# Multi-head attention, then two quantized convolutions with batch normalization

A Trainium2 kernel in Tile, and a series of changes to it. Each change is traced through the code, then its result is given.

The kernel walks `units`, one per image, head and query half. In unit `u` it computes scores, while unit `u - 1` is shifted by its maximum and exponentiated and unit `u - 2` is multiplied with the values; the first convolution of the first `NWIN` images runs in Winograd form between these steps. TensorE keeps program order through `manual_schedule`; other ready work may be reordered, and the framework derives every wait from tile accesses and slot releases. Scores, and before them the weights `w_sb`, share three slots of pool `sp`, and PSUM is split into `ps_s`, `ps_o` and `ps_m` with two slots each. Batch statistics are collected per half image in `stats`, merged with a small remainder in `few`, and turned into a scale and a bias for the second convolution and for the output.

## The inputs

The reference program's inputs, by name, type and shape:

~~~text
x: float32 [16, 128, 32, 32]
L0_conv_w_qkv: float32 [1536, 128]
L0_conv_b_qkv: float32 [1536]
L0_conv_w_out: float32 [128, 512]
L0_conv_b_out: float32 [128]
L1_conv_w1: float32 [128, 128, 3, 3]
L1_conv_w2: float32 [128, 128, 3, 3]
L1_conv_gamma1: float32 [128]
L1_conv_beta1: float32 [128]
L1_conv_gamma2: float32 [128]
L1_conv_beta2: float32 [128]
~~~

## The kernel

This version passes the check below.

~~~python
from contextlib import ExitStack
import concourse.bass as bass
import concourse.tile as tile
from concourse import bass_isa, mybir
from concourse.bass import ts
from concourse.masks import make_identity
from concourse._compat import with_exitstack
F32 = mybir.dt.float32
BF16 = mybir.dt.bfloat16
AF = mybir.ActivationFunctionType
ALU = mybir.AluOpType
AX = mybir.AxisListType
PSUM = bass.MemoryType.PSUM
NH = 4
A_LEVELS = 15.0
W_LEVELS = 7.0
BN_EPS = 1e-5
ALPHA_EPS = 1e-12
MAGIC = 12582912.0
@with_exitstack
def attention_then_quantized_convs(
    ctx: ExitStack,
    tc: tile.TileContext,
    x: bass.AP,
    wqkv: bass.AP,
    bqkv: bass.AP,
    woT: bass.AP,
    bo: bass.AP,
    cw1: bass.AP,
    cw2: bass.AP,
    bnp: bass.AP,
    out: bass.AP,
):
    nc = tc.nc
    B, C, N = x.shape
    P = 128
    assert C == P
    HALF = 512
    NHF = N // HALF
    NCH = N // P
    NPR = NCH // 2
    QCH = HALF // P
    VW = 132
    W = 32
    H = N // W
    NTAP = 9
    RPH = HALF // W
    RSPLIT = RPH + 1
    qscale = float(C) ** -0.5
    const = ctx.enter_context(tc.tile_pool(name="const", bufs=1))
    xres = ctx.enter_context(tc.tile_pool(name="xres", bufs=1))
    A_sb = const.tile([P, NH, P], F32, name="A_sb")
    M_sb = const.tile([P, NH, P], F32, name="M_sb")
    u_sb = const.tile([P, NH], F32, name="u_sb")
    bo2 = const.tile([P, 1], F32, name="bo2")
    bnp_sb = const.tile([P, 4], F32, name="bnp_sb")
    wq = [const.tile([P, NTAP, P], BF16, name=f"wq{n}") for n in range(2)]
    s2 = [const.tile([P, 1], F32, name=f"s2_{n}") for n in range(2)]
    sg = [const.tile([P, 1], F32, name=f"sg{n}") for n in range(2)]
    be = [const.tile([P, 1], F32, name=f"be{n}") for n in range(2)]
    vaug = [const.tile([P, NCH, VW], F32, name=f"vaug{i}") for i in range(2)]
    for t in vaug:
        nc.gpsimd.memset(t[:, :, P : P + 1], 1.0)
    ident = const.tile([P, P], F32, name="ident")
    make_identity(nc, ident)
    NDIR = 2
    NWIN = B - NDIR
    def new_pad(pool, i):
        t = pool.tile([P, H + 2, W + 2], BF16, name=f"pad{i}")
        nc.gpsimd.memset(t, 0.0)
        return t
    pads = [new_pad(const, i) for i in range(NDIR)]
    TH, TW = H // 2, W // 2
    NT = TH * TW
    EVEN = TW + 1
    wpad = const.tile([P, H + 2, W + 4], BF16, name="wpad")
    nc.gpsimd.memset(wpad, 0.0)
    U = const.tile([P, 4, 4, P], BF16, name="U")
    stats = [
        const.tile([P, B * NHF, nc.vector.BN_STATS_DIM], F32, name=f"stats{n}") for n in range(2)
    ]
    RFIRST = 8
    LROWS = 4
    few = [const.tile([P, 9], F32, name=f"few{n}") for n in range(2)]
    xt = [xres.tile([P, N], F32, name=f"x{b}") for b in range(B)]
    dram = ctx.enter_context(tc.tile_pool(name="dram", bufs=1, space=bass.MemoryType.DRAM))
    y_dram = [dram.tile([P, N], F32, name=f"y_dram{b}") for b in range(NWIN)]
    sp = ctx.enter_context(tc.tile_pool(name="s", bufs=3))
    ps_s = ctx.enter_context(tc.tile_pool(name="ps_s", bufs=2, space=PSUM))
    ps_o = ctx.enter_context(tc.tile_pool(name="ps_o", bufs=2, space=PSUM))
    ps_m = ctx.enter_context(tc.tile_pool(name="ps_m", bufs=2, space=PSUM))
    def quantize(pool, pad, src, scale, bias, r0=0, rows=H, tag="qt"):
        t = pool.tile([P, rows * W], F32, tag=tag, name="qt")
        nc.scalar.activation(t, src[:, r0 * W : (r0 + rows) * W], AF.Relu, bias=bias, scale=scale)
        nc.vector.tensor_scalar(t, t, A_LEVELS, MAGIC, ALU.min, ALU.add)
        nc.vector.tensor_scalar(
            pad[:, 1 + r0 : 1 + r0 + rows, 1 : W + 1],
            t.rearrange("p (h w) -> p h w", w=W),
            MAGIC,
            None,
            ALU.subtract,
        )
    def conv(pos, n, pad, y, halves=range(NHF)):
        last = B * NHF - 1
        for k in (pos * NHF + hf for hf in halves):
            top = k % NHF * RPH
            groups = [(0, RPH - LROWS, last), (RPH - LROWS, RPH, last + 1)]
            if k < last:
                groups = [(0, RPH, k)]
            for lo, hi, g in groups:
                pool, tag = ((ps_s, "s"), (ps_m, "mm"), (ps_o, "o"))[g % 3]
                ps = pool.tile([P, (hi - lo) * W], F32, tag=tag, name=f"psc{n}_{g}")
                mid = RFIRST if n == 1 and k == 0 else hi
                for r0, r1 in ((lo, mid), (mid, hi)):
                    for tap in range(NTAP if r0 < r1 else 0):
                        dy, dx = divmod(tap, 3)
                        nc.tensor.matmul(
                            ps[:, (r0 - lo) * W : (r1 - lo) * W].rearrange("p (h w) -> p h w", w=W),
                            lhsT=wq[n][:, tap, :],
                            rhs=pad[:, top + dy + r0 : top + dy + r1, dx : dx + W],
                            start=(tap == 0),
                            stop=(tap == NTAP - 1),
                        )
                nc.vector.bn_stats(few[n][:, 3:9] if g > last else stats[n][:, g, :], ps)
                nc.scalar.copy(y[:, (top + lo) * W : (top + hi) * W], ps)
    in_order = ctx.enter_context(ExitStack())
    in_order.enter_context(tc.manual_schedule(engines={mybir.EngineType.PE}))
    with ExitStack() as ph:
        pool = lambda name, bufs, **kw: ph.enter_context(tc.tile_pool(name=name, bufs=bufs, **kw))
        qp = pool("q", 4)
        mp = pool("m", 2)
        accp = pool("acc", 3)
        smp = pool("small", 4)
        wp = pool("wprep", 1)
        win = pool("win", 1)
        w_sb = sp.tile([P, NCH, HALF], F32, tag="s", name="w_sb").rearrange("p k n -> p (k n)")
        wqkv_sb = w_sb[:, 0 : NH * 3 * P].rearrange("p (h w i) -> p h w i", h=NH, w=3)
        wo_sb = w_sb[:, NH * 3 * P : NH * 4 * P].rearrange("p (h o) -> p h o", h=NH)
        bqkv_sb = wp.tile([P, NH, 3], F32, name="bqkv_sb")
        bo_sb = wp.tile([P, 1], F32, name="bo_sb")
        raws = [win.tile([P, NTAP, P], F32, tag=t, name=f"raw{t}") for t in ("T", "V")]
        nc.sync.dma_start(out=wqkv_sb[:, 0, 0:2, :], in_=wqkv[:, 0, 0:2, :])
        nc.scalar.dma_start(out=bqkv_sb, in_=bqkv)
        for f in range(NHF):
            nc.sync.dma_start(out=xt[0][:, ts(f, HALF)], in_=x[0][:, ts(f, HALF)])
        nc.scalar.dma_start(out=wqkv_sb[:, 0, 2, :], in_=wqkv[:, 0, 2, :])
        nc.scalar.dma_start(out=wo_sb, in_=woT)
        nc.scalar.dma_start(out=wqkv_sb[:, 1:NH], in_=wqkv[:, 1:NH])
        nc.scalar.dma_start(out=bo_sb, in_=bo)
        nc.scalar.dma_start(out=bnp_sb, in_=bnp)
        for b in range(1, B):
            nc.sync.dma_start(out=xt[b], in_=x[b])
            if b < 3:
                cw = (cw1, cw2)[b - 1]
                nc.sync.dma_start(out=raws[b - 1], in_=cw)
        def behind(f):
            return lambda *a, **kw: tc.keep_in_program_order(f(*a, **kw))
        vtt, vts = behind(nc.vector.tensor_tensor), behind(nc.vector.tensor_scalar)
        vbn, sact, scp = (
            behind(f) for f in (nc.vector.bn_stats, nc.scalar.activation, nc.scalar.copy)
        )
        def fold_qk(h):
            ps = ps_m.tile([P, P + 1], F32, tag="mm", name=f"psA{h}")
            wk = wqkv_sb[:, h, 1, :]
            nc.tensor.matmul(ps[:, 0:P], lhsT=wqkv_sb[:, h, 0, :], rhs=wk, start=True, stop=True)
            nc.tensor.matmul(
                ps[:, P : P + 1], lhsT=wk, rhs=bqkv_sb[:, h, 0:1], start=True, stop=True
            )
            nc.vector.tensor_copy(A_sb[:, h, :], ps[:, 0:P])
            nc.vector.tensor_copy(u_sb[:, h : h + 1], ps[:, P : P + 1])
        def fold_vo(h):
            ps = ps_m.tile([P, P], F32, tag="mm", name=f"psM{h}")
            nc.tensor.matmul(
                ps, lhsT=wqkv_sb[:, h, 2, :], rhs=wo_sb[:, h, :], start=True, stop=True
            )
            nc.scalar.copy(M_sb[:, h, :], ps)
        def fold_bias():
            ps = ps_m.tile([P, 1], F32, tag="mm", name="psb")
            for h in range(NH):
                nc.tensor.matmul(
                    ps,
                    lhsT=wo_sb[:, h, :],
                    rhs=bqkv_sb[:, h, 2:3],
                    start=(h == 0),
                    stop=(h == NH - 1),
                )
            nc.vector.tensor_tensor(bo2, ps, bo_sb, ALU.add)
        def conv_weights(n, mult, wscale):
            raw = raws[n].rearrange("p t o -> p (t o)")
            pmax = wp.tile([P, 1], F32, name=f"pmax{n}")
            tc.keep_in_program_order(
                nc.vector.tensor_reduce(pmax, raw, AX.X, ALU.max, apply_absolute_value=True)
            )
            alpha = wp.tile([P, 1], F32, name=f"alpha{n}")
            nc.gpsimd.partition_all_reduce(alpha, pmax, P, bass_isa.ReduceOp.max)
            nc.vector.tensor_scalar(alpha, alpha, ALPHA_EPS, None, ALU.add)
            ralpha = wp.tile([P, 1], F32, name=f"ralpha{n}")
            nc.vector.reciprocal(ralpha, alpha)
            nc.vector.tensor_scalar(raw, raw, ralpha, 1.0, ALU.mult, ALU.min)
            nc.vector.tensor_scalar(raw, raw, -1.0, W_LEVELS, ALU.max, ALU.mult)
            nc.vector.tensor_scalar(raw, raw, MAGIC, None, ALU.add)
            nc.vector.tensor_scalar(
                wq[n].rearrange("p t o -> p (t o)"), raw, MAGIC, wscale, ALU.subtract, ALU.mult
            )
            s = wp.tile([P, 1], F32, name=f"s{n}")
            nc.vector.tensor_scalar(
                s, alpha, 1.0 / (A_LEVELS * W_LEVELS * wscale), None, ALU.mult
            )
            nc.vector.tensor_tensor(s2[n], s, s, ALU.mult)
            nc.vector.tensor_scalar(
                sg[n], bnp_sb[:, 2 * n : 2 * n + 1], s, mult, ALU.mult, ALU.mult
            )
            nc.vector.tensor_scalar(
                be[n], bnp_sb[:, 2 * n + 1 : 2 * n + 2], mult, None, ALU.mult
            )
        def winograd_weights():
            w = wq[0].rearrange("p (dy dx) o -> p dy dx o", dx=3)
            r = win.tile([P, 4, 3, P], F32, tag="T", name="wrow")
            t = win.tile([P, 4, P], F32, tag="cd", name="wsum")
            tt, tsc = nc.vector.tensor_tensor, nc.vector.tensor_scalar
            vtt(t[:, 0:3], w[:, 0], w[:, 2], ALU.add)
            tt(r[:, 1], t[:, 0:3], w[:, 1], ALU.add)
            tt(r[:, 2], t[:, 0:3], w[:, 1], ALU.subtract)
            tsc(r[:, 0], w[:, 0], 2.0, None, ALU.mult)
            tsc(r[:, 3], w[:, 2], -2.0, None, ALU.mult)
            rf = r.rearrange("p i dx o -> p (i dx) o")
            tsc(rf, rf, 0.25, None, ALU.mult)
            tt(t, r[:, :, 0], r[:, :, 2], ALU.add)
            tt(U[:, :, 1], t, r[:, :, 1], ALU.add)
            tt(U[:, :, 2], t, r[:, :, 1], ALU.subtract)
            tsc(U[:, :, 0], r[:, :, 0], 2.0, None, ALU.mult)
            tsc(U[:, :, 3], r[:, :, 2], -2.0, None, ALU.mult)
        wino = {}
        def win_quantize(b):
            t = win.tile([P, N], F32, tag="cd", name=f"wqt{b}")
            sact(t, xt[b], AF.Relu, scale=A_LEVELS)
            vts(t, t, A_LEVELS, MAGIC, ALU.min, ALU.add)
            dst = wpad[:, 1 : H + 1, :].rearrange("p h (e k) -> p h k e", e=2)[:, :, 0:TW, :]
            vts(
                dst, t.rearrange("p (h k e) -> p h k e", k=TW, e=2), MAGIC, None, ALU.subtract
            )
        def win_rows(b, i):
            if i == 0:
                wino["R"] = win.tile([P, 4, TH, 2 * EVEN], BF16, tag="R", name=f"R{b}")
            d = wpad[:, :, 0 : 2 * EVEN].rearrange("p (h e) c -> p e h c", e=2)
            d0, d1, d2, d3 = d[:, 0, 0:TH], d[:, 1, 0:TH], d[:, 0, 1:], d[:, 1, 1:]
            in0, in1, op = (
                (d0, d2, ALU.subtract), (d1, d2, ALU.add), (d2, d1, ALU.subtract), (d1, d3, ALU.subtract),
            )[i]
            vtt(wino["R"][:, i], in0, in1, op)
        def win_columns(b, j):
            if j == 0:
                wino["V"] = win.tile([P, 4, 4 * TH, TW], BF16, tag="V", name=f"V{b}")
            r = wino["R"].rearrange("p i h c -> p (i h) c")
            d1, d3 = r[:, :, 0:TW], r[:, :, 1 : TW + 1]
            d0, d2 = r[:, :, EVEN : EVEN + TW], r[:, :, EVEN + 1 : EVEN + 1 + TW]
            in0, in1, op = (
                (d0, d2, ALU.subtract), (d1, d2, ALU.add), (d2, d1, ALU.subtract), (d1, d3, ALU.subtract),
            )[j]
            vtt(wino["V"][:, j], in0, in1, op)
        WORDER = (1, 2, 0, 3)
        def win_products(b, g):
            jj, second = divmod(g, 2)
            if g == 0:
                wino["T"] = win.tile([P, 4, 2, NT], F32, tag="T", name=f"T{b}")
            j = WORDER[jj]
            ps = ps_m.tile([P, 2, NT], F32, tag="mm", name=f"psw_{b}_{g}")
            for k, i in enumerate((0, 3) if second else (1, 2)):
                nc.tensor.matmul(
                    ps[:, k, :],
                    lhsT=U[:, i, j, :],
                    rhs=wino["V"][:, j, ts(i, TH), :],
                    start=True,
                    stop=True,
                )
            T = wino["T"][:, jj]
            if second:
                vtt(T, ps, T, ALU.add)
            else:
                m1 = win.tile([P, NT], F32, tag="m1", name=f"wm1_{b}_{g}")
                scp(m1, ps[:, 0, :])
                vtt(T[:, 0], ps[:, 1, :], m1, ALU.add)
                vtt(T[:, 1], m1, ps[:, 1, :], ALU.subtract)
        def win_inverse(b, step):
            T = wino["T"]
            if step == 0:
                wino["cd"] = win.tile([P, 2, 2, NT], F32, tag="cd", name=f"wcd{b}")
                wino["y"] = win.tile([P, N], F32, tag="y", name=f"wy{b}")
            cd, y = wino["cd"], wino["y"]
            if step < 2:
                op = (ALU.add, ALU.subtract)[step]
                vtt(cd[:, step], T[:, 0], T[:, 1], op)
            elif step < 4:
                e = step - 2
                vtt(
                    y.rearrange("p (h a w e) -> p e a h w", a=2, w=TW, e=2)[:, e],
                    cd[:, e].rearrange("p a (h w) -> p a h w", w=TW),
                    T[:, 2 + e].rearrange("p a (h w) -> p a h w", w=TW),
                    ALU.add,
                )
            else:
                for hf in range(NHF):
                    vbn(stats[0][:, b * NHF + hf, :], y[:, ts(hf, HALF)])
                nc.sync.dma_start(out=y_dram[b], in_=y)
        def win_step(u, j):
            b, r = divmod(u - PER - LAG, PER)
            if not 0 <= b < NWIN:
                return
            if r == 0 and j == 3:
                win_quantize(b)
            elif r == 1:
                win_rows(b, j)
            elif r == 2:
                win_columns(b, j)
            elif 3 <= r < 7 and j % 2 == 1:
                win_products(b, 2 * (r - 3) + j // 2)
            elif r == 7:
                win_inverse(b, j)
                if j == 3:
                    win_inverse(b, 4)
        units = [(b, h, f) for b in range(B) for h in range(NH) for f in range(NHF)]
        st, mall, qt, acc = {}, {}, {}, {}
        def project_q(b, h, f):
            ps = ps_m.tile([P, HALF], F32, tag="mm", name=f"psq_{b}_{h}_{f}")
            nc.tensor.matmul(
                ps, lhsT=A_sb[:, h, :], rhs=xt[b][:, ts(f, HALF)], start=True, stop=True
            )
            q = qp.tile([P, HALF], F32, tag="q", name=f"q_{b}_{h}_{f}")
            nc.vector.tensor_scalar(q, ps, u_sb[:, h : h + 1], qscale, ALU.add, ALU.mult)
            qt[b, h, f] = q
        def project_v(b, h, f):
            ps = ps_m.tile([P, QCH, P], F32, tag="mm", name=f"psv_{b}_{h}_{f}")
            for i in range(QCH):
                nc.tensor.matmul(
                    ps[:, i, :],
                    lhsT=xt[b][:, ts(QCH * f + i, P)],
                    rhs=M_sb[:, h, :],
                    start=True,
                    stop=True,
                )
            nc.scalar.copy(vaug[h % 2][:, QCH * f : QCH * (f + 1), 0:P], ps)
        run = {}
        def scores(u, j):
            b, h, f = units[u]
            if j == 0:
                st[u] = sp.tile([P, NCH, HALF], F32, tag="s", name=f"s_{u}")
            ps = ps_s.tile([P, 2, HALF], F32, tag="s", name=f"pss_{u}_{j}")
            for i in range(2):
                nc.tensor.matmul(
                    ps[:, i, :],
                    lhsT=xt[b][:, ts(2 * j + i, P)],
                    rhs=qt[b, h, f],
                    start=True,
                    stop=True,
                )
            nc.scalar.copy(st[u][:, 2 * j : 2 * j + 2, :], ps)
            if j == 1:
                run[u] = mp.tile([P, 2, HALF], F32, tag="run", name=f"run_{u}")
                nc.vector.tensor_tensor(run[u], ps, st[u][:, 0:2, :], ALU.max)
            elif j > 1:
                nc.vector.tensor_tensor(run[u], ps, run[u], ALU.max)
            if j == NPR - 1:
                r = run.pop(u)
                m1 = mp.tile([P, HALF], F32, tag="m1", name=f"m1_{u}")
                nc.vector.tensor_tensor(m1, r[:, 0, :], r[:, 1, :], ALU.max)
                mall[u] = mp.tile([P, HALF], F32, tag="mall", name=f"mall_{u}")
                nc.gpsimd.partition_all_reduce(mall[u], m1, P, bass_isa.ReduceOp.max)
        def shift(u, j):
            t = st[u][:, 2 * j : 2 * j + 2, :]
            m = mall[u].unsqueeze(1).broadcast_to([P, 2, HALF])
            op = vtt if u < LAG else nc.vector.tensor_tensor
            op(t, t, m, ALU.subtract)
        def exponentials(u, j0, n):
            t = st[u][:, 2 * j0 : 2 * (j0 + n), :]
            nc.scalar.activation(t, t, AF.Exp)
        pso = {}
        def attend(u, i):
            b, h, f = units[u]
            if i % 2 == 0:
                pso[u] = ps_o.tile([P, 2, VW], F32, tag="o", name=f"pso_{u}_{i}")
            ps = pso[u]
            for k in range(NCH):
                nc.tensor.matmul(
                    ps[:, i % 2, 0 : P + 1],
                    lhsT=st[u][:, k, ts(i, P)],
                    rhs=vaug[h % 2][:, k, 0 : P + 1],
                    start=(k == 0),
                    stop=(k == NCH - 1),
                )
            if h == 0 and i == 0:
                acc[b, f] = accp.tile([P, QCH, P], F32, tag="acc", name=f"acc_{b}_{f}")
            if i % 2 == 1:
                rinv = smp.tile([P, 2], F32, tag="rinv", name=f"rinv_{u}_{i}")
                nc.vector.reciprocal(rinv, ps[:, :, P])
                for k in range(2):
                    a = acc[b, f][:, i - 1 + k, :]
                    if h == 0:
                        nc.vector.tensor_scalar(
                            a, ps[:, k, 0:P], rinv[:, k : k + 1], None, ALU.mult
                        )
                    else:
                        nc.vector.scalar_tensor_tensor(
                            a, ps[:, k, 0:P], rinv[:, k : k + 1], a, ALU.mult, ALU.add
                        )
        def residual(b, f, i0=0, num=QCH):
            a = acc[b, f]
            ps = ps_m.tile([P, num * P], F32, tag="mm", name=f"psr_{b}_{f}_{i0}")
            for i in range(num):
                nc.tensor.transpose(ps[:, ts(i, P)], a[:, i0 + i, :], ident)
            dst = xt[b][:, f * HALF + i0 * P : f * HALF + (i0 + num) * P]
            nc.vector.scalar_tensor_tensor(dst, ps, bo2, dst, ALU.add, ALU.add)
        n = len(units)
        LAG = 2
        PER = NH * NHF
        fold_qk(0)
        for f in range(NHF):
            project_q(0, 0, f)
        for u in range(n + LAG):
            for j in range(NPR):
                if u < n:
                    scores(u, j)
                if u == 0:
                    if j == 0:
                        fold_vo(0)
                        fold_qk(1)
                    else:
                        fold_vo(j)
                        if j + 1 < NH:
                            fold_qk(j + 1)
                        else:
                            fold_bias()
                if 0 <= u - 1 < n and j in (1, 2):
                    per = 1 if u == n else 2
                    for k in range(2 * j - 2, 2 * j, per):
                        for i in range(k, k + per):
                            shift(u - 1, i)
                        exponentials(u - 1, k, per)
                if u < n and j == 0 and u + NHF < n:
                    project_q(*units[u + NHF])
                if u < n and j == 2 and u not in (2, 3):
                    project_v(*units[u])
                    if u == 1:
                        project_v(*units[2])
                        project_v(*units[3])
                if u == n + 1 and j == 0:
                    conv(B - 2, 0, pads[NDIR - 2], ydir[:, NDIR - 2, :], (0,))
                if u >= LAG:
                    attend(u - LAG, j)
                    pb, ph_, pf = units[u - LAG]
                    if j == 1 and pf == 0 and ph_ == 0 and pb > 0:
                        residual(pb - 1, 1)
                    if j == 1 and pf == 1 and ph_ == NH - 1:
                        residual(pb, 0)
                        if pb == B - 1:
                            residual(pb, 1, 0, QCH // 2)
                win_step(u, j)
            if u in (8, 10):
                conv_weights(u // 2 - 4, (A_LEVELS, 1.0)[u // 2 - 4], (4.0, 1.0)[u // 2 - 4])
            if u == 9:
                winograd_weights()
            b, r = divmod(u - PER - LAG, PER)
            if NWIN <= b < B and r == 2:
                quantize(win, pads[b - NWIN], xt[b], A_LEVELS, 0.0, tag="y")
            if u == n:
                ydir = sp.tile([P, NDIR, N], F32, tag="s", name="ydir")
                dummy = const.tile([P, 1], F32, name="dummy")
                nc.scalar.activation(dummy, st[n - 1][:, NCH - 1, 0:1], AF.Sqrt)
            if u >= LAG:
                st.pop(u - LAG)
        last, pad = B - 1, pads[NDIR - 1]
        quantize(win, pad, xt[last], A_LEVELS, 0.0, 0, RSPLIT, tag="y")
        residual(last, 1, QCH // 2, QCH // 2)
        conv(last - 1, 0, pads[NDIR - 2], ydir[:, NDIR - 2, :], (1,))
        quantize(win, pad, xt[last], A_LEVELS, 0.0, RSPLIT, H - RSPLIT, tag="cd")
        conv(last, 0, pad, ydir[:, NDIR - 1, :])
    yp = ctx.enter_context(tc.tile_pool(name="y", bufs=1))
    tp = ctx.enter_context(tc.tile_pool(name="tmp", bufs=3))
    NPAD = 6
    pads += [new_pad(yp, i) for i in range(len(pads), NPAD)]
    NGR = B * NHF
    def bn_params(n):
        new = lambda what, k=1: const.tile([P, k], F32, name=f"{what}{n}")
        part, mv = new("part", 2), new("mv", 2)
        count = float(NGR * HALF - LROWS * W)
        nc.vector.memset(few[n][:, 0:1], count)
        nc.vector.bn_aggr(part, stats[n].rearrange("p g s -> p (g s)"))
        nc.vector.tensor_copy(few[n][:, 1:2], part[:, 0:1])
        nc.vector.tensor_scalar(few[n][:, 2:3], part[:, 1:2], count, None, ALU.mult)
        nc.vector.bn_aggr(mv, few[n])
        mean, var = mv[:, 0:1], mv[:, 1:2]
        v, rt, r, t, rs, scale, ns, bias = (
            new(x) for x in ("v", "rt", "r", "t", "rs", "scale", "ns", "bias")
        )
        nc.vector.tensor_scalar(v, var, s2[n], BN_EPS, ALU.mult, ALU.add)
        nc.scalar.activation(rt, v, AF.Sqrt)
        nc.vector.reciprocal(r, rt)
        nc.vector.tensor_scalar(t, r, r, v, ALU.mult, ALU.mult)
        nc.vector.tensor_scalar(rs, r, sg[n], None, ALU.mult)
        nc.vector.tensor_scalar(t, t, -0.5, 1.5, ALU.mult, ALU.add)
        nc.vector.tensor_scalar(ns, t, rs, -1.0, ALU.mult, ALU.mult)
        nc.vector.tensor_scalar(scale, t, rs, None, ALU.mult)
        nc.vector.tensor_scalar(bias, mean, ns, be[n], ALU.mult, ALU.add)
        return scale, bias
    ys = {NWIN + i: ydir[:, i, :] for i in range(NDIR)}
    for b0 in range(0, NWIN, 4):
        k = min(4, NWIN - b0)
        if b0 < 8:
            t = sp.tile([P, k, N], F32, tag="s", name=f"yback{b0}")
        else:
            t = yp.tile([P, k, N], F32, name=f"yback{b0}")
        for b in range(b0, b0 + k):
            nc.sync.dma_start(out=t[:, b - b0, :], in_=y_dram[b])
            ys[b] = t[:, b - b0, :]
    scale1, bias1 = bn_params(0)
    order = [*range(NWIN, B), *range(NWIN)]
    for i, b in enumerate(order):
        pad = pads[(NDIR + i) % NPAD]
        if i == 0:
            for r0, r1 in ((0, RFIRST + 1), (RFIRST + 1, RSPLIT), (RSPLIT, H)):
                quantize(tp, pad, ys[b], scale1, bias1, r0, r1 - r0)
        else:
            quantize(tp, pad, ys[b], scale1, bias1)
        conv(i, 1, pad, ys[b])
    scale2, bias2 = bn_params(1)
    for i, b in enumerate(order):
        parts = 2 if i == 0 else 1
        for k in range(parts):
            sl = ts(k, N // parts)
            t = ys[b][:, sl]
            nc.scalar.activation(t, t, AF.Identity, bias=bias2, scale=scale2)
            nc.vector.tensor_tensor(t, t, xt[b][:, sl], ALU.add)
            nc.sync.dma_start(out=out[b][:, sl], in_=t)
def kernel(
    x,
    L0_conv_w_qkv,
    L0_conv_b_qkv,
    L0_conv_w_out,
    L0_conv_b_out,
    L1_conv_w1,
    L1_conv_w2,
    L1_conv_gamma1,
    L1_conv_beta1,
    L1_conv_gamma2,
    L1_conv_beta2,
):
    import numpy as np
    import concourse.bacc as bacc
    from concourse.bass_utils import run_bass_kernel_spmd
    x = np.asarray(x)
    b, c, h, w = x.shape
    wqkv = np.asarray(L0_conv_w_qkv).reshape(NH, 3, c, c)
    bqkv = np.asarray(L0_conv_b_qkv).reshape(NH, 3, c)
    wo = np.asarray(L0_conv_w_out).reshape(c, c, NH)
    taps = lambda v: np.asarray(v).reshape(c, c, 9).transpose(1, 2, 0)
    bn = (L1_conv_gamma1, L1_conv_beta1, L1_conv_gamma2, L1_conv_beta2)
    laid = {
        "x": x.reshape(b, c, h * w),
        "wqkv": wqkv.transpose(2, 0, 1, 3),
        "bqkv": bqkv.transpose(2, 0, 1),
        "woT": wo.transpose(1, 2, 0),
        "bo": np.asarray(L0_conv_b_out).reshape(c, 1),
        "cw1": taps(L1_conv_w1),
        "cw2": taps(L1_conv_w2),
        "bnp": np.stack([np.asarray(v) for v in bn], axis=1),
    }
    nc = bacc.Bacc("TRN2", target_bir_lowering=False, num_devices=1)
    arrays, args = {}, []
    for name, a in laid.items():
        a = np.ascontiguousarray(a)
        arrays[f"in_{name}_dram"] = a
        args.append(
            nc.dram_tensor(
                f"in_{name}_dram", a.shape, mybir.dt.from_np(a.dtype), kind="ExternalInput"
            ).ap()
        )
    args.append(nc.dram_tensor("out_0_dram", (b, c, h * w), F32, kind="ExternalOutput").ap())
    with tile.TileContext(nc, schedule_with_timeline_sim=True) as tc:
        attention_then_quantized_convs(tc, *args)
    r = run_bass_kernel_spmd(nc, [arrays], core_ids=[0])
    return r.results[0]["out_0_dram"].reshape(b, c, h, w)
~~~

## The check

Each version is built for the chip and then run in the instruction-level simulator with its race detector on. The run must end, and the outputs must be finite and agree with the reference within bounds. A version can fail by a data race (a PSUM bank conflict among them), a semaphore race, a deadlock, NaN or inf, wrong values, a read of memory that it has not written, or a refusal by the build. The simulator fills memory that was never written with NaN and refuses most reads of bytes that still belong to an earlier tile. Tile gives a tile its slot at its first write; tiles of one tag take their slots in the order in which the code first writes them, while other ready work may be reordered; a deadlock over slots is found when the kernel is built.

## Change 1, to the kernel above

~~~diff
--- before.py
+++ after.py
@@ -81,7 +81,7 @@
     ]
     RFIRST = 8
     LROWS = 4
-    few = [const.tile([P, 9], F32, name=f"few{n}") for n in range(2)]
+    few = [const.tile([P, 15], F32, name=f"few{n}") for n in range(2)]
     xt = [xres.tile([P, N], F32, name=f"x{b}") for b in range(B)]
     dram = ctx.enter_context(tc.tile_pool(name="dram", bufs=1, space=bass.MemoryType.DRAM))
     y_dram = [dram.tile([P, N], F32, name=f"y_dram{b}") for b in range(NWIN)]
~~~

The change widens each `few` tile from nine columns to fifteen and leaves every write into it and the `bn_aggr` that reads it as they were. Two things are to be checked: whether every column of `few[n]` that `bn_aggr(mv, few[n])` reads has been written, and whether the groups in `few[n]` count each element of the batch exactly once.

`few[n]` now has columns 0 to 14. `bn_params` fills three of them: `few[n][:, 0:1]` by the memset, `few[n][:, 1:2]` by `tensor_copy` and `few[n][:, 2:3]` by `tensor_scalar`. `conv` fills six more through `few[n][:, 3:9]` when `g > last`. That is columns 0 to 8. `nc.vector.bn_aggr(mv, few[n])` takes the whole tile, so it also reads columns 9 to 14, which have no writer.

The grouping is right. For the last half, `groups` sends rows 0 to 11, 384 elements, to `stats[n][:, last, :]` and rows 12 to 15, 128 elements, to `few`. `count` is `NGR * HALF - LROWS * W`, the whole batch less those 4 * 32 = 128. Each element is counted once.

The width alone decides. `bn_params(0)` comes first, and its second `bn_aggr` reads `few[0]` with nine columns written and six never written. Left-over bytes there would enter the statistics as further groups.

Verdict: it reads memory that it has not written, or goes out of bounds.

Result: the version read memory that it had not written, or went out of bounds.

~~~text
RuntimeError: Attempt to read data for sbuf tensor few0_92 (id: 28) accessed memory that's partially uninitialized
~~~

## Change 2, to the kernel above

~~~diff
--- before.py
+++ after.py
@@ -58,6 +58,8 @@
     s2 = [const.tile([P, 1], F32, name=f"s2_{n}") for n in range(2)]
     sg = [const.tile([P, 1], F32, name=f"sg{n}") for n in range(2)]
     be = [const.tile([P, 1], F32, name=f"be{n}") for n in range(2)]
+    zeros = const.tile([P, P], BF16, name="zeros")
+    nc.vector.memset(zeros, 0.0)
     vaug = [const.tile([P, NCH, VW], F32, name=f"vaug{i}") for i in range(2)]
     for t in vaug:
         nc.gpsimd.memset(t[:, :, P : P + 1], 1.0)
@@ -77,11 +79,12 @@
     nc.gpsimd.memset(wpad, 0.0)
     U = const.tile([P, 4, 4, P], BF16, name="U")
     stats = [
-        const.tile([P, B * NHF, nc.vector.BN_STATS_DIM], F32, name=f"stats{n}") for n in range(2)
+        const.tile([P, B * NHF - 1, nc.vector.BN_STATS_DIM], F32, name=f"stats{n}")
+        for n in range(2)
     ]
     RFIRST = 8
     LROWS = 4
-    few = [const.tile([P, 9], F32, name=f"few{n}") for n in range(2)]
+    few = [const.tile([P, 15], F32, name=f"few{n}") for n in range(2)]
     xt = [xres.tile([P, N], F32, name=f"x{b}") for b in range(B)]
     dram = ctx.enter_context(tc.tile_pool(name="dram", bufs=1, space=bass.MemoryType.DRAM))
     y_dram = [dram.tile([P, N], F32, name=f"y_dram{b}") for b in range(NWIN)]
@@ -89,6 +92,10 @@
     ps_s = ctx.enter_context(tc.tile_pool(name="ps_s", bufs=2, space=PSUM))
     ps_o = ctx.enter_context(tc.tile_pool(name="ps_o", bufs=2, space=PSUM))
     ps_m = ctx.enter_context(tc.tile_pool(name="ps_m", bufs=2, space=PSUM))
+    def keep_busy(n, what):
+        ps = ps_m.tile([P, QCH, P], F32, tag="mm", name=f"psz_{what}")
+        for _ in range(n):
+            nc.tensor.matmul(ps, lhsT=zeros, rhs=zeros.unsqueeze(1).broadcast_to([P, QCH, P]), start=True, stop=True)
     def quantize(pool, pad, src, scale, bias, r0=0, rows=H, tag="qt"):
         t = pool.tile([P, rows * W], F32, tag=tag, name="qt")
         nc.scalar.activation(t, src[:, r0 * W : (r0 + rows) * W], AF.Relu, bias=bias, scale=scale)
@@ -121,7 +128,8 @@
                             start=(tap == 0),
                             stop=(tap == NTAP - 1),
                         )
-                nc.vector.bn_stats(few[n][:, 3:9] if g > last else stats[n][:, g, :], ps)
+                i = 3 + 6 * (g - last)
+                nc.vector.bn_stats(stats[n][:, g, :] if g < last else few[n][:, i : i + 6], ps)
                 nc.scalar.copy(y[:, (top + lo) * W : (top + hi) * W], ps)
     in_order = ctx.enter_context(ExitStack())
     in_order.enter_context(tc.manual_schedule(engines={mybir.EngineType.PE}))
@@ -369,6 +377,8 @@
             t = st[u][:, 2 * j : 2 * j + 2, :]
             m = mall[u].unsqueeze(1).broadcast_to([P, 2, HALF])
             op = vtt if u < LAG else nc.vector.tensor_tensor
+            if u == 0 and j == NPR - 1:
+                op = nc.gpsimd.tensor_tensor
             op(t, t, m, ALU.subtract)
         def exponentials(u, j0, n):
             t = st[u][:, 2 * j0 : 2 * (j0 + n), :]
@@ -430,7 +440,7 @@
                         else:
                             fold_bias()
                 if 0 <= u - 1 < n and j in (1, 2):
-                    per = 1 if u == n else 2
+                    per = 1 if u in (1, n) else 2
                     for k in range(2 * j - 2, 2 * j, per):
                         for i in range(k, k + per):
                             shift(u - 1, i)
@@ -481,7 +491,7 @@
     def bn_params(n):
         new = lambda what, k=1: const.tile([P, k], F32, name=f"{what}{n}")
         part, mv = new("part", 2), new("mv", 2)
-        count = float(NGR * HALF - LROWS * W)
+        count = float((NGR - 1) * HALF)
         nc.vector.memset(few[n][:, 0:1], count)
         nc.vector.bn_aggr(part, stats[n].rearrange("p g s -> p (g s)"))
         nc.vector.tensor_copy(few[n][:, 1:2], part[:, 0:1])
@@ -511,6 +521,7 @@
         for b in range(b0, b0 + k):
             nc.sync.dma_start(out=t[:, b - b0, :], in_=y_dram[b])
             ys[b] = t[:, b - b0, :]
+    keep_busy(12, "norm")
     scale1, bias1 = bn_params(0)
     order = [*range(NWIN, B), *range(NWIN)]
     for i, b in enumerate(order):
~~~

The change puts both pieces of the last convolution half into `few`, gives one subtraction of unit 0 to GpSimd, splits unit 0's exponentials and adds `keep_busy` matmuls on zeros. Two things are to be checked: whether `bn_aggr` reads only written entries of `stats` and `few` with a matching `count`, and whether GpSimd's subtraction is ordered between `mall[0]` and the `Exp` on its chunk.

`stats[n]` has `B * NHF - 1` rows, 0 to `last - 1`. `conv` writes row `g` only when `g < last`; for `n == 0`, `win_inverse` writes the rows of the first `NWIN` images. So every row is written. The last half has `g = last`, giving `i = 3`, and `g = last + 1`, giving `i = 9`: columns 3 to 14 of `few`. With columns 0 to 2 from `bn_params`, all fifteen are written. `count` is `(NGR - 1) * HALF`, the rows of `stats` times 512, and `few` adds 384 + 128.

`shift(0, 3)` runs on GpSimd over `st[0][:, 6:8, :]` and `mall[0]`, both in SBUF. The Trainium skill, "GPSIMD Engine Reference", says consecutive Pool instructions do not order the cores against each other; the framework's tracked dependency on `mall[0]` supplies the wait after `partition_all_reduce`. `exponentials(0, 3, 1)` reads the same chunks, so its `Exp` waits for GpSimd.

`keep_busy(12, "norm")` reads the memset `zeros` and writes one 2 KiB bank, released after its matmuls.

Verdict: it passes the check.

Result: the version passed the check.

## Change 3, on top of change 2

~~~diff
--- before.py
+++ after.py
@@ -79,8 +79,7 @@
     nc.gpsimd.memset(wpad, 0.0)
     U = const.tile([P, 4, 4, P], BF16, name="U")
     stats = [
-        const.tile([P, B * NHF - 1, nc.vector.BN_STATS_DIM], F32, name=f"stats{n}")
-        for n in range(2)
+        const.tile([P, B * NHF, nc.vector.BN_STATS_DIM], F32, name=f"stats{n}") for n in range(2)
     ]
     RFIRST = 8
     LROWS = 4
@@ -422,7 +421,9 @@
         n = len(units)
         LAG = 2
         PER = NH * NHF
+        keep_busy(5, "start")
         fold_qk(0)
+        keep_busy(2, "fold")
         for f in range(NHF):
             project_q(0, 0, f)
         for u in range(n + LAG):
~~~

The change gives `stats` back its row for the last group and adds two `keep_busy` calls, one before and one after `fold_qk(0)`. Two things are to be checked: whether every row of `stats[n]` that `bn_aggr(part, ...)` reads is written by `conv` or `win_inverse`, and whether the never-read `psz` tiles give their `ps_m` slots back to the folds and projections that follow.

`stats[n]` now has `B * NHF` rows, and `last` is `B * NHF - 1`, the index of the final one. `win_inverse` writes rows `b * NHF + hf` for `b` below `NWIN`, all smaller than `last`. `conv` writes `stats[n][:, g, :]` only `if g < last`; at `g = last` it takes the other arm with `i = 3` and writes `few[n][:, 3:9]`. Row `last` therefore has no writer, while `bn_aggr(part, stats[n].rearrange("p g s -> p (g s)"))` reads all `B * NHF` rows.

`psz_start` and `psz_fold` are accessed by matmuls alone, so each is released when its own matmuls are done. Those matmuls read only `zeros`, which `nc.vector.memset` fills whole. With two slots under tag `mm`, `psA0` takes the second, and later tiles take what these releases and the copies out of `psA0` return. No slot is stuck.

The kernel thus reaches `bn_params(0)`, where the first `bn_aggr` reads six columns of `stats[0]` that were never written.

Verdict: it reads memory that it has not written, or goes out of bounds.

Result: the version read memory that it had not written, or went out of bounds.

~~~text
RuntimeError: Attempt to read data for sbuf tensor stats0_92 (id: 27) accessed memory that's partially uninitialized
~~~

## Change 4, on top of change 2

~~~diff
--- before.py
+++ after.py
@@ -422,30 +422,33 @@
         n = len(units)
         LAG = 2
         PER = NH * NHF
+        folds = {
+            (0, 0): [(fold_qk, 1)],
+            (0, 1): [(fold_vo, 0)],
+            (0, 2): [(fold_qk, 2)],
+            (0, 3): [(fold_vo, 1)],
+            (1, 0): [(fold_qk, 3)],
+            (1, 1): [(fold_vo, 2), (fold_vo, 3)],
+            (1, 3): [(fold_bias,)],
+        }
+        keep_busy(5, "start")
         fold_qk(0)
+        keep_busy(2, "fold")
         for f in range(NHF):
             project_q(0, 0, f)
         for u in range(n + LAG):
             for j in range(NPR):
                 if u < n:
                     scores(u, j)
-                if u == 0:
-                    if j == 0:
-                        fold_vo(0)
-                        fold_qk(1)
-                    else:
-                        fold_vo(j)
-                        if j + 1 < NH:
-                            fold_qk(j + 1)
-                        else:
-                            fold_bias()
+                for fold, *head in folds.get((u, j), ()):
+                    fold(*head)
                 if 0 <= u - 1 < n and j in (1, 2):
                     per = 1 if u in (1, n) else 2
                     for k in range(2 * j - 2, 2 * j, per):
                         for i in range(k, k + per):
                             shift(u - 1, i)
                         exponentials(u - 1, k, per)
-                if u < n and j == 0 and u + NHF < n:
+                if j == (1 if u == 0 else 0) and u + NHF < n:
                     project_q(*units[u + NHF])
                 if u < n and j == 2 and u not in (2, 3):
                     project_v(*units[u])
~~~

The change spreads the weight folds over units 0 and 1 through a `folds` table, delays unit 0's `project_q` to `j == 1` and adds two `keep_busy` calls. Two things are to be checked: whether the last fold reads `w_sb` before `st[2]` needs its slot in `sp`, and whether each head's `A_sb`, `u_sb` and `M_sb` are written before `project_q` and `project_v` read them.

Tag `s` of `sp` has three slots, first written in the order `w_sb`, `st[0]`, `st[1]`, `st[2]`. The first write of `st[2]` is the `nc.scalar.copy` of `scores(2, 0)`. The last table entry is `fold_bias` at `(1, 3)`, which reads `wo_sb` inside `w_sb`. TensorE follows program order, so its four matmuls stand ahead of those of `scores(2, 0)`. Its `ps_m` slot comes from tiles drained into `q`, `vaug`, `A_sb` or `M_sb`, none of which needs `st[2]`. `w_sb` is therefore released and `st[2]` gets its slot.

`project_q` takes `units[u + 2]`. Head 1 starts at unit 0, `j == 1`, after `fold_qk(1)` at `(0, 0)`; head 2 at unit 2, after `(0, 2)`; head 3 at unit 4, after `(1, 0)`. `project_v` uses head 0 at `(0, 2)` after `(0, 1)`, head 1 at `(1, 2)` after `(0, 3)`, and heads 2 and 3 at units 4 and 6 after `(1, 1)`. Each matmul waits for the copy that fills the fold it reads.

Verdict: it passes the check.

Result: the version passed the check.

## Change 5, to the kernel above

~~~diff
--- before.py
+++ after.py
@@ -101,28 +101,32 @@
             ALU.subtract,
         )
     def conv(pos, n, pad, y, halves=range(NHF)):
-        last = B * NHF - 1
-        for k in (pos * NHF + hf for hf in halves):
-            top = k % NHF * RPH
-            groups = [(0, RPH - LROWS, last), (RPH - LROWS, RPH, last + 1)]
-            if k < last:
-                groups = [(0, RPH, k)]
-            for lo, hi, g in groups:
-                pool, tag = ((ps_s, "s"), (ps_m, "mm"), (ps_o, "o"))[g % 3]
-                ps = pool.tile([P, (hi - lo) * W], F32, tag=tag, name=f"psc{n}_{g}")
-                mid = RFIRST if n == 1 and k == 0 else hi
-                for r0, r1 in ((lo, mid), (mid, hi)):
-                    for tap in range(NTAP if r0 < r1 else 0):
-                        dy, dx = divmod(tap, 3)
-                        nc.tensor.matmul(
-                            ps[:, (r0 - lo) * W : (r1 - lo) * W].rearrange("p (h w) -> p h w", w=W),
-                            lhsT=wq[n][:, tap, :],
-                            rhs=pad[:, top + dy + r0 : top + dy + r1, dx : dx + W],
-                            start=(tap == 0),
-                            stop=(tap == NTAP - 1),
-                        )
-                nc.vector.bn_stats(few[n][:, 3:9] if g > last else stats[n][:, g, :], ps)
-                nc.scalar.copy(y[:, (top + lo) * W : (top + hi) * W], ps)
+        for hf in halves:
+            pool, tag = ((ps_s, "s"), (ps_m, "mm"), (ps_o, "o"))[(pos * NHF + hf) % 3]
+            ps = pool.tile([P, HALF], F32, tag=tag, name=f"psc{n}_{pos}_{hf}")
+            cut = RPH - LROWS if pos * NHF + hf == B * NHF - 1 else RPH
+            first = RFIRST if n == 1 and pos == 0 and hf == 0 else 0
+            edges = [e for e in (0, first, cut, RPH)]
+            for lo, hi in zip(edges[:-1], edges[1:]):
+                if lo == hi:
+                    continue
+                for tap in range(NTAP):
+                    dy, dx = divmod(tap, 3)
+                    r0 = hf * RPH + dy
+                    nc.tensor.matmul(
+                        ps[:, lo * W : hi * W].rearrange("p (h w) -> p h w", w=W),
+                        lhsT=wq[n][:, tap, :],
+                        rhs=pad[:, r0 + lo : r0 + hi, dx : dx + W],
+                        start=(tap == 0),
+                        stop=(tap == NTAP - 1),
+                    )
+                if hi == RPH:
+                    lo = cut if cut < RPH else 0
+                    st = few[n][:, 3:9] if lo else stats[n][:, pos * NHF + hf, :]
+                    nc.vector.bn_stats(st, ps[:, lo * W : hi * W])
+                elif hi == cut:
+                    nc.vector.bn_stats(stats[n][:, pos * NHF + hf, :], ps[:, 0:hi * W])
+            nc.scalar.copy(y[:, ts(hf, HALF)], ps)
     in_order = ctx.enter_context(ExitStack())
     in_order.enter_context(tc.manual_schedule(engines={mybir.EngineType.PE}))
     with ExitStack() as ph:
~~~

The change rewrites `conv` to use one PSUM tile per half, with row ranges cut by `edges`, statistics taken inside the range loop and one copy to `y`. Two things are to be checked: whether sums of an earlier row range survive a later range's `start=True` in the same bank, and whether each `bn_stats` covers exactly the rows its entry in `stats` or `few` stands for.

`first` is 8 only for `n == 1`, `pos == 0`, `hf == 0`, so `edges` is 0, 8, 16, 16 there and the ranges are rows 0 to 7 and 8 to 15. All nine taps of the first range are issued before the second range's `start=True`. The Trainium skill, "PSUM — Partial Sum Buffer", says such a matmul clears the written bits of the whole bank but not its data. The first range is already complete and gets no further tap, so its sums stay readable, and the second range overwrites only columns 256 to 511.

With `hi == RPH` and `cut == 16`, `lo` becomes 0 and `bn_stats` takes all 512 columns, split half included. In the last half `edges` is 0, 0, 12, 16: at `hi == cut` columns 0 to 383 go to its `stats` row, and at `hi == RPH` columns 384 to 511 go to `few[n][:, 3:9]`. That matches `count`, the batch less 4 * 32 elements. The framework serializes two engines' accesses to one bank of one tile, so the first `bn_stats` and the second range's matmuls do not overlap.

Verdict: it passes the check.

Result: the version passed the check.

## Change 6, on top of change 4

~~~diff
--- before.py
+++ after.py
@@ -440,10 +440,18 @@
             for j in range(NPR):
                 if u < n:
                     scores(u, j)
-                for fold, *head in folds.get((u, j), ()):
-                    fold(*head)
+                if u == 0:
+                    if j == 0:
+                        fold_vo(0)
+                        fold_qk(1)
+                    else:
+                        fold_vo(j)
+                        if j + 1 < NH:
+                            fold_qk(j + 1)
+                        else:
+                            fold_bias()
                 if 0 <= u - 1 < n and j in (1, 2):
-                    per = 1 if u in (1, n) else 2
+                    per = 1 if u == n else 2
                     for k in range(2 * j - 2, 2 * j, per):
                         for i in range(k, k + per):
                             shift(u - 1, i)
~~~

The change puts the folds back inside unit 0, leaving the `folds` table unused, and returns unit 0's exponentials to four chunks each. Two things are to be checked: whether `fold_qk(1)` fills `A_sb` and `u_sb` before the `project_q` at `j == 1` of unit 0 reads them, and whether each paired `Exp` waits for both subtractions, including the one on GpSimd.

Unit 0 runs `fold_vo(0)` and `fold_qk(1)` at `j == 0`. `project_q(*units[2])`, which is head 1, stands at `j == 1`, after `scores(0, 1)`, `fold_vo(1)` and `fold_qk(2)`. Its matmul reads `A_sb[:, 1, :]` and its `tensor_scalar` reads `u_sb[:, 1:2]`, both filled by the `tensor_copy` calls of `fold_qk(1)`; the tracked dependencies make each reader wait. `fold_qk(3)` at `j == 2` and `fold_bias` at `j == 3` end all reads of `w_sb` inside unit 0, so its `sp` slot is free for `st[2]`.

With `per` equal to 2 at `u == 1`, `j == 1` issues `shift(0, 0)` and `shift(0, 1)` and then one `Exp` over chunks 0 to 3. At `j == 2`, `shift(0, 2)` runs on VectorE over chunks 4 and 5, and `shift(0, 3)` on GpSimd over chunks 6 and 7. `exponentials(0, 2, 2)` reads chunks 4 to 7, so its `Exp` depends on both writers, and the framework gives ScalarE a wait for each engine.

Verdict: it passes the check.

Result: the version passed the check.

## Change 7, on top of change 4

~~~diff
--- before.py
+++ after.py
@@ -448,7 +448,7 @@
                         for i in range(k, k + per):
                             shift(u - 1, i)
                         exponentials(u - 1, k, per)
-                if j == (1 if u == 0 else 0) and u + NHF < n:
+                if u < n and j == 0 and u + NHF < n:
                     project_q(*units[u + NHF])
                 if u < n and j == 2 and u not in (2, 3):
                     project_v(*units[u])
~~~

The change issues unit 0's look-ahead `project_q` at `j == 0` instead of `j == 1`, while the `folds` table stays as it is. Two things are to be checked: whether `fold_qk(1)` writes head 1's `A_sb` and `u_sb` before that `project_q` reads them, and whether the `ps_m` slots needed by the folds and the projection come free in the order TensorE issues them.

At `u == 0`, `j == 0` the loop body issues `scores(0, 0)`, then the table entry `(fold_qk, 1)`, then `project_q(*units[2])`, which is head 1. `fold_qk(1)` copies its PSUM tile into `A_sb[:, 1, :]` and `u_sb[:, 1:2]`. The projection's matmul reads the first and its `tensor_scalar` the second, so each waits for its copy through a tracked dependency. Later heads are projected from unit 2 and unit 4, after `fold_qk(2)` at `(0, 2)` and `fold_qk(3)` at `(1, 0)`.

Tag `mm` of `ps_m` has two slots. Before this point the two `psq` tiles of `project_q(0, 0, f)` occupy them. Each is drained by a `tensor_scalar` into its own `q` tile, and `qp` has four slots for the three `q` tiles made so far. Those drains need no later TensorE work, so the tile of `fold_qk(1)` gets one slot and the head 1 projection the other. TensorE meets no instruction whose slot depends on a matmul behind it.

Verdict: it passes the check.

Result: the version passed the check.

## Change 8, on top of change 4

~~~diff
--- before.py
+++ after.py
@@ -427,9 +427,10 @@
             (0, 1): [(fold_vo, 0)],
             (0, 2): [(fold_qk, 2)],
             (0, 3): [(fold_vo, 1)],
-            (1, 0): [(fold_qk, 3)],
-            (1, 1): [(fold_vo, 2), (fold_vo, 3)],
-            (1, 3): [(fold_bias,)],
+            (1, 1): [(fold_qk, 3)],
+            (1, 3): [(fold_vo, 2)],
+            (2, 1): [(fold_vo, 3)],
+            (2, 3): [(fold_bias,)],
         }
         keep_busy(5, "start")
         fold_qk(0)
~~~

The change moves later entries of the `folds` table back, so that `fold_vo(3)` and `fold_bias` are issued during unit 2. Two things are to be checked: whether all reads of `w_sb` can finish before `scores` must write `st[2]` into a slot of `sp`, and whether each head's `A_sb` and `M_sb` are ready before `project_q` and `project_v` use them.

Tag `s` of `sp` has three slots, held by `w_sb`, `st[0]` and `st[1]` when unit 2 begins. TensorE keeps program order. `scores(2, 0)` and `scores(2, 1)` fill both `ps_s` slots. The `nc.scalar.copy` that drains the first of them is the first write of `st[2]`, so it needs an `sp` slot. `scores(2, 2)` needs a `ps_s` slot and therefore waits for that copy.

Each `sp` slot is released only behind `scores(2, 2)`. `w_sb` is read by `fold_bias`, now at `(2, 3)`, after `scores(2, 3)`. `st[0]` is read by `attend(0, 2)` and `attend(0, 3)`, issued after the scores of the same `j`. `st[1]` is read in unit 3. So `scores(2, 2)` waits for the copy, the copy for a slot, and the slot for matmuls queued behind `scores(2, 2)`.

The data order is intact: `fold_qk(3)` at `(1, 1)` precedes unit 4, `fold_vo(2)` at `(1, 3)` unit 4, and `fold_vo(3)` at `(2, 1)` unit 6. The slots alone close the circle, and the kernel deadlocks.

Verdict: it deadlocks.

Result: the version deadlocked.

~~~text
DeadlockException: Deadlock detected!
Tile s_2_327 (needed by I-331, InstTensorCopy from kernel.py::364) is waiting for a slot of tag 's' of pool 's' (bufs=3); all of that tag's slots are held by s_0_213, s_1_264, w_sb_160.
Tile pss_2_2_370 (needed by I-371, InstMatmult from kernel.py::357) is waiting for a slot of tag 's' of pool 'ps_s' (bufs=2); all of that tag's slots are held by pss_2_0_328, pss_2_1_346.
If the tiles on a line above must be live at the same time, raise bufs= for their tag or give some of them another tag.
  line 592, in kernel: with tile.TileContext(nc, schedule_with_timeline_sim=True) as tc:
~~~

## Change 9, to the kernel above

~~~diff
--- before.py
+++ after.py
@@ -81,7 +81,7 @@
     ]
     RFIRST = 8
     LROWS = 4
-    few = [const.tile([P, 9], F32, name=f"few{n}") for n in range(2)]
+    few = [const.tile([P, 15], F32, name=f"few{n}") for n in range(2)]
     xt = [xres.tile([P, N], F32, name=f"x{b}") for b in range(B)]
     dram = ctx.enter_context(tc.tile_pool(name="dram", bufs=1, space=bass.MemoryType.DRAM))
     y_dram = [dram.tile([P, N], F32, name=f"y_dram{b}") for b in range(NWIN)]
@@ -121,7 +121,8 @@
                             start=(tap == 0),
                             stop=(tap == NTAP - 1),
                         )
-                nc.vector.bn_stats(few[n][:, 3:9] if g > last else stats[n][:, g, :], ps)
+                i = 3 + 6 * (g - last)
+                nc.vector.bn_stats(stats[n][:, g, :] if g < last else few[n][:, i : i + 6], ps)
                 nc.scalar.copy(y[:, (top + lo) * W : (top + hi) * W], ps)
     in_order = ctx.enter_context(ExitStack())
     in_order.enter_context(tc.manual_schedule(engines={mybir.EngineType.PE}))
@@ -369,6 +370,8 @@
             t = st[u][:, 2 * j : 2 * j + 2, :]
             m = mall[u].unsqueeze(1).broadcast_to([P, 2, HALF])
             op = vtt if u < LAG else nc.vector.tensor_tensor
+            if u == 0 and j == NPR - 1:
+                op = nc.gpsimd.tensor_tensor
             op(t, t, m, ALU.subtract)
         def exponentials(u, j0, n):
             t = st[u][:, 2 * j0 : 2 * (j0 + n), :]
~~~

The change widens `few`, sends both pieces of the last convolution half there, and gives one subtraction of unit 0 to GpSimd, leaving the shape of `stats` and the formula for `count` alone. Two things are to be checked: whether every row of `stats[n]` read by `bn_aggr` is written, and whether `count` equals the number of elements that `part` summarises.

`stats[n]` keeps `B * NHF` rows, and `last` is the index of the final one. `conv` writes a row only `if g < last`; for the last half, `g = last` goes to `few[n][:, 3:9]` and `g = last + 1` to `few[n][:, 9:15]`. `win_inverse` writes only rows of images below `NWIN`, all smaller than `last`. So row `last` has no writer, yet `bn_aggr(part, stats[n].rearrange("p g s -> p (g s)"))` reads every row.

`count` is still `NGR * HALF - LROWS * W`, the batch less 128 elements. The written rows hold `(NGR - 1) * HALF`, the batch less 512, so `count` is 384 too large. Those 384 elements also arrive through columns 3 to 8 of `few`, so the merged count would exceed the batch by 384. This is a second fault, but it reaches `mv` only through `bn_aggr(mv, few[n])`.

The read of `stats[0]` in `bn_params(0)` comes before that, because columns 1 and 2 of `few` are computed from `part`. The kernel stops there, on six columns that were never written.

Verdict: it reads memory that it has not written, or goes out of bounds.

Result: the version read memory that it had not written, or went out of bounds.

~~~text
RuntimeError: Attempt to read data for sbuf tensor stats0_90 (id: 26) accessed memory that's partially uninitialized
~~~
